# A change to a kernel

A Trainium2 kernel in raw Bass. Each change is traced through the code before it is run; then its result is given, and at the end why.

## The inputs

The reference program's inputs, by name, type and shape:

~~~text
x: float32 [3125, 64]
src: int32 [100000]
dst: int32 [100000]
edge_attr_64: float32 [100000, 64]
L0_gnn_Wq: float32 [64, 256]
L0_gnn_Wk: float32 [64, 256]
L0_gnn_Wv: float32 [64, 256]
L0_gnn_Wo: float32 [256, 64]
L0_gnn_gamma: float32 [64]
L0_gnn_beta: float32 [64]
L1_gnn_W0: float32 [3, 64, 64]
L1_gnn_b0: float32 [64]
L1_gnn_W1: float32 [3, 64, 64]
L1_gnn_b1: float32 [64]
L2_gnn_W1: float32 [64, 128]
L2_gnn_b1: float32 [128]
L2_gnn_ln_g: float32 [128]
L2_gnn_ln_b: float32 [128]
L2_gnn_W2: float32 [128, 64]
L2_gnn_b2: float32 [64]
L2_gnn_eps: float32 [1]
L3_gnn_fc_w: float32 [64, 64]
L3_gnn_attn_w: float32 [1, 128]
~~~

## The kernel

This version passes the check below. Parts that the changes do not touch are left out, as marked.

~~~python
from contextlib import ExitStack
import numpy as np
import concourse.bass as bass
import concourse.mybir as mybir
F32 = mybir.dt.float32
BF16 = mybir.dt.bfloat16
I32 = mybir.dt.int32
I16 = mybir.dt.int16
ALU = mybir.AluOpType
ACT = mybir.ActivationFunctionType
AX = mybir.AxisListType
P = 128
N = 3125
D = 64
E = 100000
H = 4
NB = -(-N // P)
NP = NB * P
LAST = N - (NB - 1) * P
TP = 125
T = 8
GE = TP * T
G = E // GE
W = 40
SUB = 16
# ... lines 26 to 32 left out
HK = KEYS // 2
# ... lines 34 to 41 left out
C2 = 40
# ... lines 43 to 47 left out
ROW = D + 2
# ... lines 49 to 58 left out
class Own:
    def __init__(self, eng, sem, base=0):
        self.eng, self.sem, self.base, self.n = eng, sem, base, 0
    def did(self, ins):
        ins.then_inc(self.sem, 1)
        self.n += 1
        return self.n
    def settle(self, step=None):
        self.eng.wait_ge(self.sem, self.base + (step or self.n))
    def step(self, ins):
        self.did(ins)
        self.settle()
def over(ap, shape):
    return ap.unsqueeze(2).to_broadcast(shape)
# ... lines 73 to 86 left out
def root(nc, st, b):
    return nc.scalar.activation(st[:, 3, 0:b], st[:, 2, 0:b], ACT.Sqrt)
def prepare(nc, I, S, sb, sem):
    B = S.A
    at = [0]
    def carve(cols, dt=F32):
# ... lines 93 to 95 left out
    X = carve(NB * D).rearrange("p (b f) -> p b f", b=NB)
    Hn = carve(NB * D).rearrange("p (b f) -> p b f", b=NB)
    tmp = carve(NB * D).rearrange("p (b f) -> p b f", b=NB)
# ... lines 99 to 101 left out
    rows = "p (c e) -> p c e"
# ... lines 103 to 110 left out
    HT = carve(NP)
# ... lines 112 to 119 left out
    with nc.Block() as block:
        @block.sync
        def _(sp):
# ... lines 123 to 142 left out
        def _(g):
            own = Own(g, q["ownp"])
            own.did(g.memset(S.ident[:, :], 0.0))
            g.iota(ramp, pattern=[[1, KEYS]], base=0, channel_multiplier=0).then_inc(q["const"], 1)
            g.iota(S.third[:, :], pattern=[[0, 1]], base=0, channel_multiplier=171).then_inc(q["const"], 1)
            for t in range(T):
                op = g.memset(offI[:, t:t + 1], OFF[t])
            op.then_inc(q["const"], 1)
            own.settle()
            g.affine_select(out=S.ident[:, :], in_=S.ident[:, :], compare_op=ALU.not_equal, fill=1.0, base=0,
                            pattern=[[-1, P]], channel_multiplier=1).then_inc(q["const"], 1)
        @block.vector
        def _(v):
# ... lines 156 to 176 left out
                v.sem_inc(q["var"], 1)
# ... lines 178 to 190 left out
        def _(act):
# ... lines 192 to 217 left out
        def _(pe):
# ... lines 219 to 253 left out
def order(nc, I, S, sb, sem):
    B = S.A
    at = [0]
    def carve(cols, dt=F32):
# ... lines 258 to 260 left out
    K = C2 * TC
    src, dst, hiI, pos, cbI = (carve(K, I32)[0:TP, :] for _ in range(5))
    hi = carve(K + TC)[0:TP, :]
    rank, main, over_, xa, xb, t1 = (carve(K)[0:TP, :] for _ in range(6))
# ... lines 265 to 284 left out
    offs, count1, c1 = carve(T), carve(4), carve(4)
# ... lines 286 to 301 left out
    with nc.Block() as block:
        @block.sync
        def _(sp):
            sp.dma_start(src.rearrange("p (c t) -> p c t", t=TC), I["src"].rearrange("(c p t) -> p c t", p=TP, t=TC)).then_inc(q["src"], 16)
            sp.dma_start(dst.rearrange("p (c t) -> p c t", t=TC), I["dst"].rearrange("(c p t) -> p c t", p=TP, t=TC)).then_inc(q["dst"], 16)
            sp.dma_start(dg[0:C2, :], I["dst"].rearrange("(g e) -> g e", g=C2)).then_inc(q["dgrp"], 16)
            sp.dma_start(dg1[0:G, :], I["dst"].rearrange("(g e) -> g e", g=G)).then_inc(q["dgrp1"], 16)
            sp.wait_ge(q["zero"], 1)
            sp.dma_start(S.zrow.unsqueeze(0), zrow[0:1, :]).then_inc(q["zrow"], 16)
            sp.wait_ge(q["d16"], 1)
            sp.dma_start(S.dst16.rearrange("(g e) -> g e", g=G), dg16[0:G, :]).then_inc(q["stored"], 16)
            sp.wait_ge(q["items1"], 1)
            sp.dma_start(S.items.rearrange("(p c) k -> p (c k)", p=P), item1.rearrange("p c k -> p (c k)")).then_inc(q["stored"], 16)
            sp.wait_ge(q["pairs"], 1)
            sp.dma_start(S.pairs.rearrange("(c p t) k -> p c (t k)", p=TP, t=TC),
                         pairs.rearrange("p (c t) k -> p c (t k)", t=TC)).then_inc(q["stored"], 16)
            sp.wait_ge(q["items"], 1)
            sp.dma_start(S.items2.rearrange("(p c) k -> p (c k)", p=P), item.rearrange("p c k -> p (c k)")).then_inc(q["stored"], 16)
            sp.wait_ge(q["pos"], 1)
            sp.dma_start(S.pos, pos).then_inc(q["stored"], 16)
            sp.wait_ge(q["stored"], 80)
        @block.scalar
        def _(act):
            act.wait_ge(q["zrow"], 16)
            n = OVB * ROW // ZL
            act.dma_start(S.sorted[0:OVB, :].rearrange("(n r) c -> n (r c)", n=n),
                          S.zrow.unsqueeze(0).to_broadcast([n, ZL])).then_inc(S.cleared, 16)
        @block.gpsimd
        def _(g):
# ... lines 331 to 363 left out
        def _(v):
# ... lines 365 to 447 left out
            v.sem_inc(q["rows"], 1)
# ... lines 449 to 491 left out
        def _(pe):
# ... lines 493 to 523 left out
def attend(nc, I, S, sb, sem):
    HT = T // 2
# ... lines 526 to 532 left out
    prod = sb("prod", [P, HT * H * D], F32)
    at = sb("at", [P, T, SUB], BF16)
# ... lines 535 to 545 left out
    key, top = (small[0:TP, k, 0:T] for k in range(2))
# ... lines 547 to 556 left out
    with nc.Block() as block:
        @block.sync
        def _(sp):
# ... lines 560 to 582 left out
        def _(g):
# ... lines 584 to 607 left out
        def _(v):
# ... lines 609 to 632 left out
            with v.Fori(0, pairs_of(v)) as j:
                for s in range(2):
# ... lines 635 to 644 left out
                    def products(hf):
                        v.wait_ge(q["scores"], 2 * i + hf + 1)
                        v.wait_ge(q["summed"], 2 * i + hf + 2)
                        for t in range(HT):
                            v.wait_ge(got[s][HT * hf + t], j * 16 + 16)
                        v.tensor_tensor(prod[0:TP, :].rearrange("p (t h f) -> p t h f", t=HT, h=H),
                                        S.ps[0:TP, hf * 1024:(hf + 1) * 1024].rearrange("p (t h f) -> p t h f", t=HT, h=H),
                                        hsrc[0:TP, s, HT * hf:HT * (hf + 1), :].unsqueeze(2).to_broadcast(four),
                                        ALU.mult).then_inc(q["scores_free"], 1)
# ... lines 654 to 657 left out
                    def add_counts(k):
                        part = S.Apad[:, 0:NB * NP].rearrange("p (b n) -> p b n", b=NB)[:, :, bass.ds(b + k * (W // 2), W // 2)]
                        seen = S.ps[:, 2048 + 512 * k:2048 + 512 * k + HK].rearrange("p (w b) -> p b w", b=NB)
# ... lines 661 to 705 left out
        def _(act):
# ... lines 707 to 714 left out
            def rows(n, s, seen):
# ... lines 716 to 741 left out
        def _(pe):
# ... lines 743 to 749 left out
            def weigh(n, s):
                pe.wait_ge(q["u_free"], n + 1)
                pe.wait_ge(q["ao"], n + 1)
                sums = S.ps[0:D, 3072:3072 + H * W]
                pe.matmul(sums, blank[:, 0:D], blank[:, 0:H * W], start=True, stop=False, skip_group_check=True)
                for t in range(T):
                    mm = pe.matmul(sums.rearrange("d (h w) -> d h w", h=H)[:, :, OFF[t]:OFF[t] + SUB], hsrc[0:TP, s, t, :],
                                   AO[0:TP, t, :, :], start=False, stop=(t == T - 1), skip_group_check=True)
                mm.then_inc(q["ao_free"], 1)
                pe.wait_ge(q["ao_free"], n + 2)
                pe.sem_inc(q["u"], 1)
# ... lines 761 to 769 left out
            with pe.Fori(0, n) as j:
                for s in range(2):
# ... lines 772 to 789 left out
                    for t in range(T):
                        pe.wait_ge(q["hot"], T * i + t + 1)
                        k0, k1 = OFF[t] * NB, OFF[t] * NB + SK
                        for k in range(2):
                            c0, c1 = max(k0, k * HK), min(k1, (k + 1) * HK)
# ... lines 795 to 811 left out
def linear_pe(nc, S, q, srcs, XT, weights, width):
    pe = nc.tensor
    K = srcs[0].shape[2]
# ... lines 815 to 838 left out
def spread(nc, I, S, sb, sem):
    f3 = [P, NB, D]
    flat = "p b f -> p (b f)"
    work = sb("w_work", [P, 6144], F32)
    view = lambda a, b: work[:, a:b]
    T0, T1, X = (view(k * NB * D, (k + 1) * NB * D).rearrange("p (b f) -> p b f", f=D) for k in range(3))
# ... lines 845 to 853 left out
    bias = sb("c_b", [P, 2, D], F32)
    zeros = sb("c_zeros", [P, SP3 * D], BF16)
    UN = 5
# ... lines 857 to 860 left out
    GN = 5
    WIDE = GN * P
    es = view(0, 2 * NB * ROW).rearrange("p (s b c) -> p s b c", s=2, b=NB)
# ... lines 864 to 884 left out
    mp = S.R[:, 1500:1500 + GN * SP3 * D].bitcast(BF16).rearrange("p (s b d f) -> p s b d f", s=2, b=GN, d=SP3)
    pidx = S.R[:, 1460:1462]
# ... lines 887 to 893 stand in the diff
    qr = {n: sem("r_" + n) for n in ("load0", "load1", "sc0", "sc1", "packed", "tail", "ready", "carrier", "acarrier")}
    qm = {n: sem("m_" + n) for n in (
# ... lines 896 to 902 stand in the diff
        return S.A[:, r * NP + c * P:r * NP + (c + 1) * P]
    def pairs_of(eng):
# ... lines 905 to 907 left out
    with nc.Block() as block:
        @block.sync
        def _(sp):
            sp.dma_start(T0, S.h0.rearrange("(b p) f -> p b f", p=P)).then_inc(q["h"], 16)
            sp.wait_ge(q["pads"], 1)
            sp.dma_start(X[:, 0:NB - 1, :], I["x"][0:(NB - 1) * P, :].rearrange("(b p) f -> p b f", p=P)).then_inc(q["x"], 16)
# ... lines 914 to 916 left out
            for k, (w, b) in enumerate(((I["L1_gnn_W0"], I["L1_gnn_b0"]), (I["L1_gnn_W1"], I["L1_gnn_b1"]))):
                sp.dma_start(Wc[:, k, :, :], w.rearrange("k i o -> i k o")).then_inc(qc["w"], 16)
                sp.dma_start(bias[:, k, :], b.unsqueeze(0).to_broadcast([P, D])).then_inc(qc["w"], 16)
            sp.wait_ge(S.cleared, 16)
            r = sp.value_load(S.ovn[0:1, 2:3], min_val=0, max_val=E)
            sp.dma_start(S.sorted[bass.ds(r + OVB, P), :], S.zrow[0:ROW].unsqueeze(0).to_broadcast([P, ROW])).then_inc(qr["tail"], 16)
            def half(c, hf):
                sp.dma_start(load[0:TP, hf, :, 0:D],
                             I["edge_attr_64"][bass.ds(c * CE, CE), :].rearrange("(p t) f -> p t f", t=TC)[:, hf * HALF:(hf + 1) * HALF, :]
                             ).then_inc(qr[f"load{hf}"], 16)
                sp.dma_start(pr[0:TP, hf, :, :],
                             S.pairs[bass.ds(c * CE, CE), :].rearrange("(p t) k -> p t k", t=TC)[:, hf * HALF:(hf + 1) * HALF, :]
                             ).then_inc(qr[f"load{hf}"], 16)
# ... lines 930 to 943 stand in the diff
            g.iota(rampI, pattern=[[1, P]], base=1, channel_multiplier=0).then_inc(qm["consti"], 1)
            g.iota(hiI, pattern=[[P, NB]], base=0, channel_multiplier=0).then_inc(qm["consti"], 1)
            g.iota(pidxI, pattern=[[0, 1]], base=0, channel_multiplier=1).then_inc(qm["consti"], 1)
            g.wait_ge(qr["tail"], 16)
            with g.Fori(0, C2) as c:
# ... lines 949 to 958 left out
            with g.Fori(0, rest_of(g)) as k:
                g.wait_ge(qm["oidx"], k + 1)
                g.sem_inc(qr["carrier"], 1)
                g.indirect_dma_start(out=ohg, out_offset=None, in_=S.h2[:, :],
                                     in_offset=bass.IndirectOffsetOnAxis(ap=oidx[:, 0:1], axis=0)).then_inc(qm["ohg"], 16)
        @block.tensor
        def _(pe):
            for b in range(NB):
                if b % 8 == 0 and b >= 16:
                    pe.wait_ge(q["hpt_free"], b // 8 - 1)
                mm = pe.transpose(S.ps[:, 3072 + 512 * (b // 8 % 2) + D * (b % 8):3072 + 512 * (b // 8 % 2) + D * (b % 8) + D],
# ... lines 970 to 976 stand in the diff
                for m in range(c):
                    pe.matmul(S.bank[n % 3 * 2][:, m * P:(m + 1) * P], block_at(i, j + m), S.identb[:, :], start=True, stop=True)
# ... lines 979 to 981 left out
            pe.wait_ge(q["back_v"], len(groups))
            pe.wait_ge(q["back_a"], len(groups))
# ... lines 984 to 1017 left out
            pe.sem_inc(qm["sc"], 2)
# ... lines 1019 to 1035 left out
            with pe.Fori(0, pairs_of(pe)) as jj:
                for s in range(2):
# ... lines 1038 to 1057 left out
                    def scatter(n):
# ... lines 1059 to 1065 left out
                        mm.then_inc(qm["sc"], 1)
# ... lines 1067 to 1070 left out
            with pe.Fori(0, rest_of(pe)) as k:
                pe.wait_ge(qm["omsg"], k + 1)
                for b in range(NB):
                    pe.wait_ge(qm["ob"], k * NB + b + 1)
# ... lines 1075 to 1080 stand in the diff
            act.wait_ge(q["var"], 1)
            root(nc, st, NB).then_inc(q["root"], 1)
            act.wait_ge(q["store"], 1)
            act.dma_start(S.xs.rearrange("(p b) f -> p b f", p=P), X).then_inc(q["stored"], 16)
            act.wait_ge(q["var2"], 1)
            root(nc, st, NB).then_inc(q["root2"], 1)
            for n in range(7):
                w = min(512, NP - 512 * n)
                act.wait_ge(q["row"], n + 1)
                act.copy(S.hpT[0:1, 512 * n:512 * n + w], S.bank[n % 6][0:1, 0:w]).then_inc(q["rowc"], 1)
            act.wait_ge(q["rdeg"], 1)
# ... lines 1092 to 1111 left out
            def bring(i, s, g, b):
                act.dma_start(spot[:, s, :], S.items2[bass.ds(i, 1), :].to_broadcast([P, 2])).then_inc(qm[f"spot{s}"], 16)
                act.dma_start(hw[:, s, :, :], S.h3[bass.ds(b, P)]).then_inc(qm[f"hw{s}"], 16)
                act.wait_ge(qr["ready"], g * 2 + 2)
                act.dma_start(es[:, s, :, :], S.sorted[bass.ds(g * SLOTS, SLOTS), :].rearrange("(p b) c -> p b c", p=P)).then_inc(qm[f"es{s}"], 16)
# ... lines 1117 to 1145 left out
        def _(v):
# ... lines 1147 to 1171 left out
            norm_steps(nc, own, T0, T0, T1, st, D, False, turn_of(q, "var", "root"))
            v.wait_ge(q["gam"], 32)
            v.wait_ge(q["x"], 32)
            row = lambda k: gam[:, k, :].unsqueeze(1).to_broadcast(f3)
# ... lines 1176 to 1178 left out
            v.sem_inc(q["store"], 1)
            norm_steps(nc, own, X, T0, T1, st, D, True, turn_of(q, "var2", "root2"))
            tb = T1.rearrange(flat).bitcast(BF16).rearrange("p (b n) -> p b n", n=P)
            wide = [P, NB - 1, P]
# ... lines 1183 to 1190 left out
            v.sem_inc(q["rdeg"], 1)
# ... lines 1192 to 1199 left out
            for c in range(2):
                for k, (src, out) in enumerate(((T0, T1), (T1, T2))):
# ... lines 1202 to 1205 left out
                    v.sem_inc(qc["ready"], 1)
                    sf = src.rearrange(flat)
                    of = out.rearrange(flat)
                    with v.Fori(0, NB // UN) as i:
                        mine = Own(v, p["own"], i * (UN * 3))
                        for m in range(UN):
                            b = i * UN + m
                            cols = bass.ds(i * (UN * D) + m * D, D)
# ... lines 1214 to 1230 left out
                    v.sem_inc(lins[c]["lin_used"], 1)
# ... lines 1232 to 1235 left out
            norm_steps(nc, own, T1, T0, T2, st, D, True, turn_of(qc, "var", "root"))
# ... lines 1237 to 1266 left out
            with v.Fori(0, pairs_of(v)) as jj:
                for s in range(2):
                    i = jj * 2 + s
                    for n in range(GN):
                        k = (5 * s + n) % 2
                        cols = slice(n * GN, (n + 1) * GN)
# ... lines 1273 to 1283 left out
                        v.tensor_tensor(mp[:, k, :, 2, :], msg[:, k, :, :], mp[:, k, :, 1, :], ALU.subtract).then_inc(qm["low"], 1)
# ... lines 1285 to 1287 left out
            v.sem_inc(qm["ob_free"], GN)
            REST = 9
            with v.Fori(0, rest_of(v)) as k:
# ... lines 1291 to 1303 left out
                for b in range(NB):
                    v.wait_ge(qm["ob_free"], k * NB + b + 1)
                    op = v.tensor_scalar(olo[:, b % GN, :], ramp1, own_hi[:, b:b + 1], None, ALU.is_equal).then_inc(qm["ob"], 1)
                v.wait_ge(qm["ob_free"], k * NB + NB + GN)
                v.sem_inc(qm["o_free"], 1)
                mine.step(v.tensor_copy(of[:, 1:2], of[:, 0:1]))
# ... lines 1310 to 1316 stand in the diff
    W1 = sb("l_w1", [D, 2 * D], F32)
    W2 = sb("l_w2", [2 * D, D], F32)
    rows = sb("l_rows", [P, 3, 2 * D], F32)
    b2 = sb("l_b2", [P, D], F32)
    eps = sb("l_eps", [P, 1], F32)
# ... lines 1322 to 1336 stand in the diff
            sp.dma_start(X, S.x2.rearrange(flat, p=P)).then_inc(q["x"], 16)
            sp.dma_start(W1[:, :], I["L2_gnn_W1"]).then_inc(q["w"], 16)
            sp.dma_start(W2[:, :], I["L2_gnn_W2"]).then_inc(q["w"], 16)
            for k, r in enumerate((I["L2_gnn_b1"], I["L2_gnn_ln_g"], I["L2_gnn_ln_b"])):
                sp.dma_start(rows[:, k, :], r.unsqueeze(0).to_broadcast([P, 2 * D])).then_inc(q["w"], 16)
            sp.dma_start(b2[:, :], I["L2_gnn_b2"].unsqueeze(0).to_broadcast([P, D])).then_inc(q["w"], 16)
# ... lines 1343 to 1354 stand in the diff
            pe.transpose(S.bank[0][0:D, 0:D], fc[:, :], S.ident[0:D, 0:D])
            pe.matmul(S.bank[1][0:D, 0:2], fc[:, :], att[:, :], start=True, stop=True).then_inc(q["fct"], 1)
            pe.wait_ge(q["in1"], 1)
            pe.wait_ge(q["w"], 96)
            linear_pe(nc, S, lins[0], [Hm], XT, [W1[:, :]], 2 * D)
            pe.wait_ge(q["in2"], 1)
            linear_pe(nc, S, lins[1], [Y], XT, [W2[:, :]], D)
# ... lines 1362 to 1369 stand in the diff
            act.copy(Wz[:, 0:D], S.bank[0][0:D, 0:D]).then_inc(q["wz"], 1)
            act.copy(Wz[:, D:D + 2], S.bank[1][0:D, 0:2]).then_inc(q["wz"], 1)
            linear_act(nc, S, lins[0], 1, D, XT)
            act.wait_ge(q["var"], 1)
            root(nc, st, NB).then_inc(q["root"], 1)
            linear_act(nc, S, lins[1], 1, 2 * D, XT)
# ... lines 1376 to 1383 stand in the diff
            v.wait_ge(q["h"], 32)
            own.step(v.scalar_tensor_tensor(Y[:, :, 0:D], Hm, eps[:, :], acc, ALU.mult, ALU.add))
            own.step(v.tensor_tensor(Hm, Hm, Y[:, :, 0:D], ALU.add))
            v.sem_inc(q["in1"], 1)
            v.wait_ge(q["w"], 96)
            for b in range(NB):
                v.wait_ge(lins[0]["lin"], b + 1)
                v.tensor_tensor(Y[:, b, :], S.bank[4 + b % 2][:, 0:2 * D], rows[:, 0, :], ALU.add).then_inc(lins[0]["lin_used"], 1)
            v.wait_ge(lins[0]["lin_used"], NB)
            def turn_of(var, done):
                def f():
                    v.sem_inc(q[var], 1)
                    v.wait_ge(q[done], 1)
                return f
            norm_steps(nc, own, Y, Y, tmp, st, 2 * D, False, turn_of("var", "root"))
            row = lambda k: rows[:, k, :].unsqueeze(1).to_broadcast([P, NB, 2 * D])
            own.step(v.tensor_tensor(tmp, tmp, row(1), ALU.mult))
            own.step(v.tensor_tensor(tmp, tmp, row(2), ALU.add))
            own.step(v.tensor_scalar(Y, tmp, 0.0, None, ALU.max))
            v.sem_inc(q["in2"], 1)
            v.wait_ge(q["x"], 16)
            own.step(v.tensor_tensor(X, X, b2[:, :].unsqueeze(1).to_broadcast(f3), ALU.add))
            for b in range(NB):
# ... lines 1407 to 1612 stand in the diff
            return lambda name, shape, dt: stack.enter_context(nc.sbuf_tensor(name, shape, dt))
        taken = []
        def sem(name):
            taken.append(nc.alloc_semaphore(name))
            return taken[-1]
        def dram(name, shape, dt=F32):
            return nc.dram_tensor(name, shape, dt, kind="Internal").ap()
        keep = sb_in(ctx)
        S = Shared()
        S.Apad = keep("A", [P, PAD + NB * NP], BF16)
        S.A = S.Apad[:, PAD:PAD + NB * NP]
        S.ident = keep("ident", [P, P], F32)
        S.identb = keep("identb", [P, P], BF16)
# ... lines 1626 to 1632 stand in the diff
        S.bank = [S.ps[:, 512 * k:512 * (k + 1)] for k in range(8)]
        S.items = dram("items", [P * IC, 2], I32)
        S.h0, S.xs, S.hs, S.x2, S.h2 = (dram(n, [NP, D]) for n in ("h0", "x1", "h1", "x2", "h2"))
        S.edges = dram("edge_table", [G, TP, 5, T])
        S.dst16 = dram("dst_rows", [E], I16)
        S.r3 = dram("r3", [NPW, SP3, H * D], BF16)
        S.h3 = dram("h3", [NP3, SP3, D], BF16)
        S.items2 = dram("items2", [P * IC2, 2], I32)
        S.pairs = dram("edge_pairs", [E, 2])
# ... lines 1642 to 1652 stand in the diff
                more = sb_in(layer0)
                S.Mo = more("Mo", [D, H * D], F32)
                S.ramp = more("ramp", [P, KEYS], I16)
                prepare(nc, I, S, None, sem)
                order(nc, I, S, None, sem)
                S.before = list(taken)
                taken.clear()
                with ExitStack() as scratch:
                    attend(nc, I, S, sb_in(scratch), sem)
# ... lines 1662 to 1671 stand in the diff
def kernel(**inputs):
    import numpy as _np
# ... lines 1674 to 1686 left out
~~~

## The check

Each version is built for the chip and then run in the instruction-level simulator with its race detector on. The run must end, and the outputs must be finite and agree with the reference within bounds. A version can fail by a data race, a semaphore race, a deadlock, NaN or inf, wrong values, a read of memory that it has not written, or a refusal by the build. The simulator fills memory that was never written with NaN and refuses most reads of bytes that still belong to an earlier tile. The race detector takes semaphore waits and drains, with what follows from them, as order. Queue order serves between TensorE's matmuls and transposes, except in the row-tile case below; on another engine it does not order a compute instruction's write after an earlier compute instruction's read, whatever the distance. It also counts as data races, when nothing orders them, two engines on one PSUM bank and 32-partition quadrant, reads included; two matmuls from different row tiles of one tiling mode into one bank and quadrant; and two Pool instructions in which different Q7 cores both read or both write the same 16 partitions, the cores being counted from each operand's start partition. A wait on an engine's compute instruction covers its earlier compute instructions. Most reads of SBUF or PSUM bytes last written under another tensor's name are refused, padding included.

## Change 1, to the kernel above

~~~diff
--- before.py
+++ after.py
@@ -887,7 +887,7 @@
     pidxI = view(5975, 5976).bitcast(I32)
     q = {n: sem("t_" + n) for n in (
         "x", "h", "gam", "own", "pair", "back_v", "back_a", "hpt", "hpt_free", "one", "var", "root", "turned",
-        "rdeg", "rootd", "store", "stored", "var2", "root2", "pads", "all", "row", "rowc")}
+        "rdeg", "rootd", "again", "store", "stored", "var2", "root2", "pads", "all", "row", "rowc")}
     qc = {n: sem("c_" + n) for n in ("w", "ready", "var", "root", "x", "xdone", "hdone", "stored", "blk", "zeros", "own")}
     props = [{n: sem(f"c_{n}{k}") for n in ("prod", "free", "own")} for k in range(4)]
     lins = [{n: sem(f"c_{n}{k}") for n in LINEAR} for k in range(2)]
@@ -896,7 +896,11 @@
         "es0", "es1", "hw0", "hw1", "spot0", "spot1", "const", "consti", "own", "own2", "dl", "bc", "oht", "hg", "x", "hi", "rem", "mid", "low", "lo",
         "sc", "cleared", "oes", "oidx", "ohg", "ob", "ob_free", "omsg", "o_free")}
     spans = [S.bank[k][:, 0:WIDE // 2].bitcast(BF16) for k in range(2)]
-    groups = [(i, j, min(4, NB - j)) for i in range(NB) for j in range(i + 1, NB, 4)]
+    groups = [(i, j, min(4, i - j)) for i in range(1, NB) for j in range(0, i, 4)]
+    kept = [sem(f"t_kept{k}") for k in range(5)]
+    KR = 5 * NP
+    AFTER = 23
+    TAKE = 2
     ACC = 2048
     acc = S.ps[:, ACC:ACC + NB * D].rearrange("p (b f) -> p b f", f=D)
     def block_at(r, c):
@@ -930,14 +934,26 @@
                 sp.dma_start(to[0:TP, hf, :], S.pos[:, bass.ds(c * TC + hf * HALF, HALF)]).then_inc(qr[f"load{hf}"], 16)
             for hf in range(2):
                 half(0, hf)
-            with sp.Fori(0, C2 - 1) as c:
+            def both(c):
                 for hf in range(2):
                     sp.wait_ge(qr[f"sc{hf}"], c * (16 * HALF) + 16 * HALF)
                     sp.sem_inc(qr["ready"], 1)
                     half(c + 1, hf)
+            def again(r):
+                sp.dma_start(S.A[:, bass.ds(r * NP, TAKE * NP)], S.counts[:, bass.ds(r * NP, TAKE * NP)]).then_inc(q["again"], 16)
+            with sp.Fori(0, AFTER) as c:
+                both(c)
+            sp.wait_ge(props[3]["prod"], NB)
+            with sp.Fori(0, NB // TAKE) as c:
+                both(c + AFTER)
+                again(c * TAKE)
+            with sp.Fori(AFTER + NB // TAKE, C2 - 1) as c:
+                both(c)
+            sp.dma_start(S.A[:, (NB - 1) * NP:NB * NP], S.counts[:, (NB - 1) * NP:NB * NP]).then_inc(q["again"], 16)
             for hf in range(2):
                 sp.wait_ge(qr[f"sc{hf}"], C2 * 16 * HALF)
                 sp.sem_inc(qr["ready"], 1)
+            sp.wait_ge(q["again"], 16 * (NB // TAKE + 1))
         @block.gpsimd
         def _(g):
             nc.clear_and_free_semaphores(S.done)
@@ -970,7 +986,10 @@
                                   S.hpT[:, b * P:(b + 1) * P], S.ident[0:D, 0:D])
                 if b % 8 == 7 or b == NB - 1:
                     mm.then_inc(q["hpt"], 1)
+            pe.wait_ge(kept[0], 16)
             for n, (i, j, c) in enumerate(groups):
+                if j == 0 and i % 5 == 0:
+                    pe.wait_ge(kept[i // 5], 16)
                 if n >= 3:
                     pe.wait_ge(q["back_v"], n - 2)
                     pe.wait_ge(q["back_a"], n - 2)
@@ -1075,6 +1094,8 @@
                     pe.matmul(acc[:, b, :], olo[:, b % GN, :], omsg, start=False, stop=False, skip_group_check=True).then_inc(qm["ob_free"], 1)
         @block.scalar
         def _(act):
+            for k in range(5):
+                act.dma_start(S.counts[:, k * KR:(k + 1) * KR], S.A[:, k * KR:(k + 1) * KR]).then_inc(kept[k], 16)
             for n, (i, j, c) in enumerate(groups):
                 act.wait_ge(q["pair"], n + 1)
                 act.copy(S.A[:, i * NP + j * P:i * NP + (j + c) * P], S.bank[n % 3 * 2 + 1][:, 0:c * P]).then_inc(q["back_a"], 1)
@@ -1310,7 +1331,7 @@
                 assert mine.n == REST
 def mlp(nc, I, S, sb, sem):
     f3 = [P, NB, D]
-    X, Hm = (sb(n, f3, F32)[:, :, :] for n in ("l_x", "l_h"))
+    X, Z, Hm = S.X[:, :, :], S.Z, sb("l_h", f3, F32)[:, :, :]
     Y, tmp = (sb(n, [P, NB, 2 * D], F32)[:, :, :] for n in ("l_y", "l_tmp"))
     st = sb("l_st", [P, 4, NB], F32)[:, :, :]
     XT = sb("l_XT", [P, 2, P], F32)
@@ -1322,15 +1343,12 @@
     fc = sb("l_fc", [D, D], F32)
     att = sb("l_att", [D, 2], F32)
     Wz = sb("l_wz", [D, D + 2], F32)
-    esT = sb("l_esT", [NB, P], F32)
     acc = S.ps[:, 2048:2048 + NB * D].rearrange("p (b f) -> p b f", f=D)
-    q = {n: sem("l_" + n) for n in ("x", "h", "w", "w3", "own", "var", "root", "in1", "in2", "in3", "store", "stored",
-                                    "fct", "wz", "var2", "root2", "es", "est", "estc")}
+    q = {n: sem("l_" + n) for n in ("x", "h", "w", "w3", "own", "var", "root", "in1", "in2", "in3", "fct", "wz", "var2", "root2")}
     lins = [{n: sem(f"l_{n}{k}") for n in LINEAR} for k in range(3)]
     with nc.Block() as block:
         @block.sync
         def _(sp):
-            by = "(b p) f -> p b f"
             flat = "(p b) f -> p b f"
             sp.dma_start(Hm, S.h2.rearrange(flat, p=P)).then_inc(q["h"], 16)
             sp.dma_start(eps[:, :], I["L2_gnn_eps"].unsqueeze(0).to_broadcast([P, 1])).then_inc(q["h"], 16)
@@ -1343,12 +1361,6 @@
             sp.dma_start(fc[:, :], I["L3_gnn_fc_w"]).then_inc(q["w3"], 16)
             with nc.allow_non_contiguous_dma(reason="128 values, once"):
                 sp.dma_start(att[:, :], I["L3_gnn_attn_w"].rearrange("o (k c) -> c (o k)", k=2)).then_inc(q["w3"], 16)
-            sp.wait_ge(q["store"], 1)
-            sp.dma_start(S.x3.rearrange(by, p=P), X).then_inc(q["stored"], 16)
-            sp.wait_ge(q["estc"], 1)
-            sp.dma_start(S.z.rearrange(flat, p=P), Y[:, :, 0:D + 2]).then_inc(q["stored"], 16)
-            sp.dma_start(S.es.rearrange("(b p) -> b p", p=P), esT[:, :]).then_inc(q["stored"], 16)
-            sp.wait_ge(q["stored"], 48)
         @block.tensor
         def _(pe):
             pe.wait_ge(q["w3"], 32)
@@ -1362,8 +1374,6 @@
             pe.wait_ge(q["in3"], 1)
             pe.wait_ge(q["wz"], 2)
             linear_pe(nc, S, lins[2], [Hm], XT, [Wz[:, :]], D + 2)
-            pe.wait_ge(q["es"], 1)
-            pe.transpose(S.bank[0][0:NB, 0:P], Y[:, :, D], S.ident[:, :]).then_inc(q["est"], 1)
         @block.scalar
         def _(act):
             act.wait_ge(q["fct"], 1)
@@ -1376,8 +1386,6 @@
             act.wait_ge(q["var2"], 1)
             root(nc, st, NB).then_inc(q["root2"], 1)
             linear_act(nc, S, lins[2], 1, D, XT)
-            act.wait_ge(q["est"], 1)
-            act.copy(esT[:, :], S.bank[0][0:NB, 0:P]).then_inc(q["estc"], 1)
         @block.vector
         def _(v):
             own = Own(v, q["own"])
@@ -1407,206 +1415,171 @@
                 v.wait_ge(lins[1]["lin"], b + 1)
                 v.tensor_tensor(X[:, b, :], X[:, b, :], S.bank[4 + b % 2][:, 0:D], ALU.add).then_inc(lins[1]["lin_used"], 1)
             v.wait_ge(lins[1]["lin_used"], NB)
-            v.sem_inc(q["store"], 1)
             norm_steps(nc, own, X, Hm, tmp[:, :, 0:D], st, D, True, turn_of("var2", "root2"))
             v.sem_inc(q["in3"], 1)
             for b in range(NB):
                 v.wait_ge(lins[2]["lin"], b + 1)
-                v.tensor_copy(Y[:, b, 0:D + 2], S.bank[4 + b % 2][:, 0:D + 2]).then_inc(lins[2]["lin_used"], 1)
+                v.tensor_copy(Z[:, b, :], S.bank[4 + b % 2][:, 0:D + 2]).then_inc(lins[2]["lin_used"], 1)
             v.wait_ge(lins[2]["lin_used"], NB)
-            v.sem_inc(q["es"], 1)
 def gat(nc, I, S, sb, sem, out):
-    CUT = [0, 7, 13, 19, NB]
+    BIG = 1e30
+    CUT = [0, 512, 1024, 1536, 2048, 2560, NP]
     NC = len(CUT) - 1
-    WIDE = 7 * P
-    qrow = sb("g_q", [P, NP], F32)
-    mask = sb("g_mask", [P, WIDE], F32)
-    prob = sb("g_prob", [P, NC, WIDE], F32)
-    Z = sb("g_z", [P, NB, D + 2], F32)
-    low = sb("g_low", [P, 2, WIDE], F32)
-    PT = sb("g_pt", [P, 3, 4 * P], F32)
-    xb = sb("g_x", [P, D], F32)
-    ob = sb("g_o", [P, D], F32)
-    c = sb("g_c", [P, 16], F32)
-    edc = sb("g_ed", [P, NB], F32)
+    BYPOOL = (1, 3, 5)
+    rows = sb("g_rows", [P, 2, NP], F32)
+    wide = sb("g_wide", [P, NP], F32)
+    sc = sb("g_s", [P, 2, NB], F32)
+    run, seen = rows[:, 0, :], rows[:, 1, :].bitcast(BF16).rearrange("p (s n) -> p s n", s=2)
+    r1, r2 = rows[:, 0, :], rows[:, 1, :]
+    oT = rows[0:D + 1, 0, :]
+    top, arg, ref, c1, c2 = (wide[:, k * NB:(k + 1) * NB] for k in range(5))
+    X, Z, A = S.X, S.Z, S.A
+    GR = -(-NB // 4)
     q = {n: sem("g_" + n) for n in (
-        "z", "es", "own", "own2", "clip", "clip_free", "prob", "weigh", "top", "top_free", "high", "pt", "ptc", "pt_used",
-        "num", "num_free", "x", "x_free", "ob", "ob_free", "out", "ready", "mid")}
-    def size(k):
-        return (CUT[k + 1] - CUT[k]) * P
-    GR = -(-NB // 4)
+        "start", "seen", "max", "turned", "top", "cols", "row1", "row2", "got1", "got2",
+        "y", "e", "weigh_v", "weigh_g", "used", "moved_a", "moved_v", "back", "done", "out", "own", "own2", "ownp")}
+    outs = [(0, 7), (7, 14), (14, 21), (21, NB)]
+    home = (7, 0, 1, 2)
+    def bank_of(n):
+        return S.ps[:, 512 * n:512 * n + min(512, NP - 512 * n)]
     with nc.Block() as block:
+        @block.scalar
+        def _(act):
+            for b in range(NB):
+                if b >= 2:
+                    act.wait_ge(q["max"], b)
+                nc.scalar.activation(seen[:, b % 2, :], A[:, b * NP:(b + 1) * NP], ACT.Copy, bias=-BIG / 2, scale=BIG).then_inc(q["seen"], 1)
+            for n in range(GR):
+                act.wait_ge(q["row1"], n + 1)
+                act.copy(r1[:, 512 * n:min(512 * n + 512, NP)], bank_of(n)).then_inc(q["got1"], 1)
+            for b in range(NB):
+                for k in range(NC):
+                    act.wait_ge(q["y"], b * NC + k + 1)
+                    part = wide[:, CUT[k]:CUT[k + 1]]
+                    nc.scalar.activation(part, part, ACT.Exp, bias=sc[:, 1, b:b + 1]).then_inc(q["e"], 1)
+            act.wait_ge(q["used"], NB * NC)
+            for n in (0, 2, 4, 6):
+                act.copy(oT[:, 512 * n:min(512 * n + 512, NP)], bank_of(n)[0:D + 1]).then_inc(q["moved_a"], 1)
+        @block.gpsimd
+        def _(g):
+            own = Own(g, q["ownp"])
+            for b in range(NB):
+                for k in BYPOOL:
+                    part = wide[:, CUT[k]:CUT[k + 1]]
+                    g.wait_ge(q["e"], b * NC + k + 1)
+                    own.step(g.tensor_scalar(part, part, BIG, None, ALU.min))
+                    g.tensor_tensor(part, part, A[:, b * NP + CUT[k]:b * NP + CUT[k + 1]], ALU.mult).then_inc(q["weigh_g"], 1)
+        @block.tensor
+        def _(pe):
+            pe.wait_ge(q["max"], NB + 1)
+            for n in range(GR):
+                for c in range(4 * n, min(4 * n + 4, NB)):
+                    mm = pe.transpose(S.bank[n][:, (c % 4) * P:(c % 4 + 1) * P], run[:, c * P:(c + 1) * P], S.ident[:, :])
+                mm.then_inc(q["turned"], 1)
+            pe.wait_ge(q["cols"], 1)
+            for n in range(GR):
+                for c in range(4 * n, min(4 * n + 4, NB)):
+                    mm = pe.transpose(S.bank[n][:, (c % 4) * P:(c % 4 + 1) * P], c1[:, c:c + 1].to_broadcast([P, P]), S.ident[:, :])
+                mm.then_inc(q["row1"], 1)
+            for n in range(GR):
+                if n >= 1:
+                    pe.wait_ge(q["got1"], n)
+                for c in range(4 * n, min(4 * n + 4, NB)):
+                    mm = pe.transpose(S.bank[(n + 7) % 8][:, (c % 4) * P:(c % 4 + 1) * P], c2[:, c:c + 1].to_broadcast([P, P]), S.ident[:, :])
+                mm.then_inc(q["row2"], 1)
+            pe.wait_ge(q["got1"], GR)
+            pe.wait_ge(q["got2"], GR)
+            by_g = by_v = 0
+            for b in range(NB):
+                for k in range(NC):
+                    if k in BYPOOL:
+                        by_g += 1
+                        pe.wait_ge(q["weigh_g"], by_g)
+                    else:
+                        by_v += 1
+                        pe.wait_ge(q["weigh_v"], by_v)
+                    for c in range(CUT[k], CUT[k + 1], 512):
+                        w = min(512, CUT[k + 1] - c)
+                        mm = pe.matmul(S.ps[0:D + 1, c:c + w], Z[:, b, 0:D + 1], wide[:, c:c + w],
+                                       start=(b == 0), stop=(b == NB - 1))
+                    mm.then_inc(q["used"], 1)
+            pe.wait_ge(q["moved_a"], 4)
+            pe.wait_ge(q["moved_v"], 3)
+            for n, (c0, c1_) in enumerate(outs):
+                for c in range(c0, c1_):
+                    mm = pe.transpose(S.bank[home[n]][:, (c - c0) * (D + 1):(c - c0 + 1) * (D + 1)], oT[:, c * P:(c + 1) * P],
+                                      S.ident[0:D + 1, 0:D + 1])
+                mm.then_inc(q["back"], 1)
+        @block.vector
+        def _(v):
+            v.memset(run, -BIG / 2).then_inc(q["max"], 1)
+            for b in range(NB):
+                v.wait_ge(q["seen"], b + 1)
+                v.wait_ge(q["max"], b + 1)
+                v.scalar_tensor_tensor(run, seen[:, b % 2, :], Z[:, b, D:D + 1], run,
+                                       ALU.min, ALU.max).then_inc(q["max"], 1)
+            own = Own(v, q["own"])
+            own.did(v.tensor_scalar(sc[:, 0, :], Z[:, :, D], 0.99, None, ALU.mult))
+            own.did(v.tensor_scalar(sc[:, 1, :], Z[:, :, D], 0.01, None, ALU.mult))
+            for n in range(GR):
+                c = min(4, NB - 4 * n)
+                v.wait_ge(q["turned"], n + 1)
+                own.did(v.tensor_reduce(top[:, 4 * n:4 * n + c], S.bank[n][:, 0:c * P].rearrange("p (c n) -> p c n", n=P), AX.X, ALU.max))
+            own.settle()
+            own.step(v.tensor_tensor(arg, top, Z[:, :, D + 1], ALU.add))
+            own.step(v.scalar_tensor_tensor(ref, arg, 0.01, arg, ALU.mult, ALU.max))
+            own.did(v.tensor_tensor(c1, Z[:, :, D + 1], ref, ALU.subtract))
+            own.step(v.scalar_tensor_tensor(c2, Z[:, :, D + 1], 0.01, ref, ALU.mult, ALU.subtract))
+            own.step(v.memset(Z[:, :, D], 1.0))
+            v.sem_inc(q["cols"], 1)
+            for n in range(GR):
+                v.wait_ge(q["row2"], n + 1)
+                v.tensor_copy(r2[:, 512 * n:min(512 * n + 512, NP)], S.bank[(n + 7) % 8][:, 0:min(512, NP - 512 * n)]).then_inc(q["got2"], 1)
+            v.wait_ge(q["got1"], GR)
+            v.wait_ge(q["got2"], GR)
+            def weigh(n):
+                b, k = n // NC, n % NC
+                if k in BYPOOL:
+                    return
+                part = wide[:, CUT[k]:CUT[k + 1]]
+                v.wait_ge(q["e"], n + 1)
+                v.scalar_tensor_tensor(part, part, BIG, A[:, b * NP + CUT[k]:b * NP + CUT[k + 1]], ALU.min, ALU.mult
+                                       ).then_inc(q["weigh_v"], 1)
+            for n in range(NB * NC):
+                b, k = n // NC, n % NC
+                if n >= NC:
+                    v.wait_ge(q["used"], n - NC + 1)
+                v.scalar_tensor_tensor(wide[:, CUT[k]:CUT[k + 1]], r1[:, CUT[k]:CUT[k + 1]], sc[:, 0, b:b + 1],
+                                       r2[:, CUT[k]:CUT[k + 1]], ALU.add, ALU.max).then_inc(q["y"], 1)
+                if n >= 2:
+                    weigh(n - 2)
+            weigh(NB * NC - 2)
+            weigh(NB * NC - 1)
+            v.wait_ge(q["used"], NB * NC)
+            for n in (1, 3, 5):
+                v.tensor_copy(oT[:, 512 * n:512 * n + 512], bank_of(n)[0:D + 1]).then_inc(q["moved_v"], 1)
+            den = sc.rearrange("p k b -> p (k b)")
+            tmp = wide[:, 0:NB * D].rearrange("p (b f) -> p b f", f=D)
+            for n, (a, z) in enumerate(outs):
+                own = Own(v, q["own2"], n * 5)
+                num = S.bank[home[n]][:, 0:(z - a) * (D + 1)].rearrange("p (c f) -> p c f", f=D + 1)
+                v.wait_ge(q["back"], n + 1)
+                own.step(v.tensor_scalar(den[:, a:z], num[:, :, D], 0.0, None, ALU.is_equal))
+                own.step(v.tensor_tensor(den[:, a:z], den[:, a:z], num[:, :, D], ALU.add))
+                own.step(v.reciprocal(den[:, a:z], den[:, a:z]))
+                own.step(v.tensor_tensor(tmp[:, a:z, :], num[:, :, 0:D], over(den[:, a:z], [P, z - a, D]), ALU.mult))
+                own.step(v.tensor_tensor(X[:, a:z, :], X[:, a:z, :], tmp[:, a:z, :], ALU.add))
+                v.sem_inc(q["done"], 1)
         @block.sync
         def _(sp):
-            sp.dma_start(qrow[:, :], S.es.unsqueeze(0).to_broadcast([P, NP])).then_inc(q["es"], 16)
-            sp.dma_start(Z[:, :, :], S.z.rearrange("(p b) f -> p b f", p=P)).then_inc(q["z"], 16)
-            with sp.Fori(0, NB - 1) as j:
-                sp.wait_ge(q["x_free"], j + 1)
-                sp.dma_start(xb[:, :], S.x3[bass.ds(j * P, P), :]).then_inc(q["x"], 16)
-                sp.wait_ge(q["ob"], j + 1)
-                sp.dma_start(out[bass.ds(j * P, P), :], ob[:, :]).then_inc(q["out"], 16)
-                sp.wait_ge(q["out"], j * 16 + 16)
-                sp.sem_inc(q["ob_free"], 1)
-            sp.wait_ge(q["x_free"], NB)
-            sp.dma_start(xb[:, :], S.x3[(NB - 1) * P:NP, :]).then_inc(q["x"], 16)
-            sp.wait_ge(q["ob"], NB)
-            sp.dma_start(out[(NB - 1) * P:N, :], ob[0:LAST, :]).then_inc(q["out"], 16)
-            sp.wait_ge(q["out"], NB * 16)
-        @block.vector
-        def _(v):
-            own = Own(v, q["own"])
-            v.sem_inc(q["x_free"], 1)
-            v.sem_inc(q["ob_free"], 1)
-            v.sem_inc(q["num_free"], 1)
-            v.sem_inc(q["high"], 2)
-            v.wait_ge(q["es"], 16)
-            own.step(v.tensor_reduce(c[:, 0:1], qrow[:, :], AX.X, ALU.min))
-            own.step(v.tensor_scalar(c[:, 1:2], c[:, 0:1], -1.0, 1.0, ALU.mult, ALU.add))
-            own.step(v.tensor_scalar(qrow[:, :], qrow[:, :], c[:, 1:2], None, ALU.add))
-            v.wait_ge(q["z"], 16)
-            own.step(v.tensor_scalar(edc[:, :], Z[:, :, D + 1], c[:, 1:2], None, ALU.subtract))
-            own.step(v.memset(Z[:, :, D], 1.0))
-            v.sem_inc(q["ready"], 1)
-            BOUND, END = 2 * NC + 6, 4
-            def greatest(mine, j, k):
-                a, n = CUT[k] * P, size(k)
-                mine.did(v.scalar_tensor_tensor(mask[:, 0:n], S.A[:, bass.ds(j * NP + a, n)], 1.0, qrow[:, a:a + n],
-                                                ALU.min, ALU.mult))
-                return lambda: mine.step(v.tensor_reduce(c[:, 4 + k:5 + k], mask[:, 0:n], AX.X, ALU.max))
-            def clip(j, k):
-                a, n = CUT[k] * P, size(k)
-                v.wait_ge(q["clip_free"], j * NC + k + 1)
-                v.tensor_scalar(prob[:, k, 0:n], qrow[:, a:a + n], c[:, 8:9], None, ALU.min).then_inc(q["clip"], 1)
-            def bound(mine, j):
-                v.wait_ge(q["top_free"], j + 1)
-                mine.did(v.tensor_copy(c[:, 11:12], edc[:, bass.ds(j, 1)]))
-                mine.step(v.tensor_reduce(c[:, 8:9], c[:, 4:4 + NC], AX.X, ALU.max))
-                mine.step(v.tensor_tensor(c[:, 12:13], c[:, 8:9], c[:, 11:12], ALU.add))
-                mine.step(v.scalar_tensor_tensor(c[:, 12:13], c[:, 12:13], 0.01, c[:, 12:13], ALU.mult, ALU.max))
-                mine.did(v.tensor_tensor(c[:, 9:10], c[:, 11:12], c[:, 12:13], ALU.subtract))
-                mine.step(v.scalar_tensor_tensor(c[:, 10:11], c[:, 11:12], 0.01, c[:, 12:13], ALU.mult, ALU.subtract))
-                v.sem_inc(q["top"], 1)
-                for k in range(NC - 1):
-                    clip(j, k)
-            def greater(j, k):
-                n = size(k)
-                v.wait_ge(q["prob"], j * NC + k + 1)
-                v.tensor_tensor(prob[:, k, 0:n], prob[:, k, 0:n], low[:, k % 2, 0:n], ALU.max).then_inc(q["high"], 1)
-            def finish(mine, j):
-                v.wait_ge(q["num"], j + 1)
-                num = S.bank[6]
-                mine.step(v.tensor_scalar(c[:, 12:13], num[:, D:D + 1], 0.0, None, ALU.is_equal))
-                mine.step(v.tensor_tensor(c[:, 13:14], num[:, D:D + 1], c[:, 12:13], ALU.add))
-                mine.step(v.reciprocal(c[:, 14:15], c[:, 13:14]))
-                v.wait_ge(q["x"], j * 16 + 16)
-                v.wait_ge(q["ob_free"], j + 1)
-                mine.step(v.scalar_tensor_tensor(ob[:, :], num[:, 0:D], c[:, 14:15], xb[:, :], ALU.mult, ALU.add))
-                v.sem_inc(q["num_free"], 1)
-                v.sem_inc(q["ob"], 1)
-                v.sem_inc(q["x_free"], 1)
-            mine = Own(v, q["own2"])
-            for k in range(NC):
-                reduced = greatest(mine, 0, k)
-                mine.settle()
-                reduced()
-            bound(mine, 0)
-            def weights(mine, j, last_block):
-                for k in range(NC):
-                    reduced = greatest(mine, j + 1, k)
-                    if k == 0:
-                        clip(j, NC - 1)
-                    greater(j, k)
-                    mine.settle()
-                    reduced()
-                    if k == 0 and last_block:
-                        finish(mine, j - 1)
-                bound(mine, j + 1)
-            weights(mine, 0, False)
-            with v.Fori(0, NB - 2) as j:
-                mine = Own(v, q["own2"], j * (BOUND + END) + 2 * BOUND)
-                weights(mine, j + 1, True)
-                assert mine.n == BOUND + END
-            mine = Own(v, q["own2"], NB * BOUND + (NB - 2) * END)
-            clip(NB - 1, NC - 1)
-            for k in range(NC):
-                greater(NB - 1, k)
-            finish(mine, NB - 2)
-            finish(mine, NB - 1)
-        @block.scalar
-        def _(act):
-            act.sem_inc(q["top_free"], 1)
-            act.wait_ge(q["ready"], 1)
-            def exponentials(j, k):
-                n = size(k)
-                if k == 0:
-                    act.wait_ge(q["top"], j + 1)
-                act.wait_ge(q["clip"], j * NC + k + 1)
-                act.wait_ge(q["high"], j * NC + k + 1)
-                nc.scalar.activation(low[:, k % 2, 0:n], prob[:, k, 0:n], ACT.Exp, bias=c[:, 10:11], scale=0.01).then_inc(q["mid"], 1)
-                act.wait_ge(q["mid"], j * NC + k + 1)
-                nc.scalar.activation(prob[:, k, 0:n], prob[:, k, 0:n], ACT.Exp, bias=c[:, 9:10]).then_inc(q["prob"], 1)
-            def bring(j, n0, n1):
-                for n in range(n0, n1):
-                    act.wait_ge(q["pt"], j * GR + n + 1)
-                    w = min(4, NB - 4 * n) * P
-                    act.copy(PT[:, n % 3, 0:w], S.bank[n % 4][:, 0:w]).then_inc(q["ptc"], 1)
-            def of_block(j, more):
-                exponentials(j, 1)
-                exponentials(j, 2)
-                bring(j, 0, 1)
-                exponentials(j, 3)
-                bring(j, 1, 3)
-                act.wait_ge(q["prob"], j * NC + NC)
-                act.sem_inc(q["top_free"], 1)
-                bring(j, 3, 4)
-                if more:
-                    exponentials(j + 1, 0)
-                bring(j, 4, GR)
-            assert NC == 4 and GR == 7
-            exponentials(0, 0)
-            with act.Fori(0, NB - 1) as j:
-                of_block(j, True)
-            of_block(NB - 1, False)
-        @block.gpsimd
-        def _(g):
-            with g.Fori(0, NB) as j:
-                for k in range(NC):
-                    a, n = CUT[k] * P, size(k)
-                    g.wait_ge(q["high"], j * NC + k + 3)
-                    g.tensor_tensor(prob[:, k, 0:n], prob[:, k, 0:n], S.A[:, bass.ds(j * NP + a, n)], ALU.mult).then_inc(q["weigh"], 1)
-        @block.tensor
-        def _(pe):
-            pe.sem_inc(q["clip_free"], NC)
-            pe.wait_ge(q["ready"], 1)
-            with pe.Fori(0, NB) as j:
-                def products(n):
-                    pe.wait_ge(q["ptc"], j * GR + n + 1)
-                    if n == 0:
-                        pe.wait_ge(q["num_free"], j + 1)
-                    for b in range(4 * n, min(4 * n + 4, NB)):
-                        mm = pe.matmul(S.bank[6][:, 0:D + 1], PT[:, n % 3, (b % 4) * P:(b % 4 + 1) * P], Z[:, b, 0:D + 1],
-                                       start=(b == 0), stop=(b == NB - 1))
-                    mm.then_inc(q["pt_used"], 1)
-                for n in range(GR):
-                    for b in range(4 * n, min(4 * n + 4, NB)):
-                        k = max(x for x in range(NC) if CUT[x] <= b)
-                        if b == CUT[k]:
-                            pe.wait_ge(q["weigh"], j * NC + k + 1)
-                        at = (b - CUT[k]) * P
-                        mm = pe.transpose(S.bank[n % 4][:, (b % 4) * P:(b % 4 + 1) * P], prob[:, k, at:at + P], S.ident[:, :])
-                    mm.then_inc(q["pt"], 1)
-                    if n >= 2:
-                        products(n - 2)
-                    done = sum(CUT[k + 1] <= 4 * n + 4 for k in range(NC)) - sum(CUT[k + 1] <= 4 * n for k in range(NC))
-                    if n == GR - 1:
-                        done = 1
-                    if done:
-                        pe.wait_ge(q["pt"], j * GR + n + 1)
-                        pe.sem_inc(q["clip_free"], done)
-                products(GR - 2)
-                products(GR - 1)
-                pe.wait_ge(q["pt_used"], j * GR + GR)
-                pe.sem_inc(q["num"], 1)
+            for n, (a, z) in enumerate(outs):
+                sp.wait_ge(q["done"], n + 1)
+                if z < NB:
+                    sp.dma_start(out[a * P:z * P, :].rearrange("(b p) f -> p b f", p=P), X[:, a:z, :]).then_inc(q["out"], 16)
+                else:
+                    sp.dma_start(out[a * P:(NB - 1) * P, :].rearrange("(b p) f -> p b f", p=P), X[:, a:NB - 1, :]).then_inc(q["out"], 16)
+                    sp.dma_start(out[(NB - 1) * P:N, :], X[0:LAST, NB - 1, :]).then_inc(q["out"], 16)
+            sp.wait_ge(q["out"], 16 * (len(outs) + 1))
 def build(nc, I, out):
     with ExitStack() as ctx:
         def sb_in(stack):
@@ -1626,7 +1599,6 @@
         S.count = keep("count", [1, 3], I32)
         S.third = keep("third", [P, 1], I32)
         S.thirdf = keep("thirdf", [P, 1], F32)
-        S.dinv = keep("dinv", [P, 3, NB], F32)
         S.ovn = keep("ovn", [1, 8], I32)
         S.cleared = nc.alloc_semaphore("cleared")
         S.ps = ctx.enter_context(nc.psum_tensor("ps", [P, 4096], F32))
@@ -1642,11 +1614,10 @@
         S.pos = dram("places", [TP, C2 * TC], I32)
         S.sorted = dram("sorted_edges", [SORTED, ROW])
         S.zrow = dram("zero_row", [ZL])
-        S.x3 = dram("x3", [NP, D])
-        S.z = dram("z", [NP, D + 2])
-        S.es = dram("es", [NP])
+        S.counts = dram("counts", [P, NB * NP], BF16)
         with ExitStack() as graph:
             S.R = sb_in(graph)("R", [P, NPW], F32)
+            S.dinv = sb_in(graph)("dinv", [P, 3, NB], F32)
             S.hpw = S.R[0:D, :]
             S.hpT = S.R[0:D, PAD:NPW]
             with ExitStack() as layer0:
@@ -1662,10 +1633,13 @@
                 S.done = list(taken)
             with ExitStack() as scratch:
                 spread(nc, I, S, sb_in(scratch), sem)
-        with ExitStack() as scratch:
-            mlp(nc, I, S, sb_in(scratch), sem)
-        with ExitStack() as scratch:
-            gat(nc, I, S, sb_in(scratch), sem, out)
+        with ExitStack() as tail:
+            S.X = sb_in(tail)("X", [P, NB, D], F32)
+            S.Z = sb_in(tail)("Z", [P, NB, D + 2], F32)
+            with ExitStack() as scratch:
+                mlp(nc, I, S, sb_in(scratch), sem)
+            with ExitStack() as scratch:
+                gat(nc, I, S, sb_in(scratch), sem, out)
 _INS = ['x', 'src', 'dst', 'edge_attr_64', 'L0_gnn_Wq', 'L0_gnn_Wk', 'L0_gnn_Wv', 'L0_gnn_Wo', 'L0_gnn_gamma',
         'L0_gnn_beta', 'L1_gnn_W0', 'L1_gnn_b0', 'L1_gnn_W1', 'L1_gnn_b1', 'L2_gnn_W1', 'L2_gnn_b1', 'L2_gnn_ln_g',
         'L2_gnn_ln_b', 'L2_gnn_W2', 'L2_gnn_b2', 'L2_gnn_eps', 'L3_gnn_fc_w', 'L3_gnn_attn_w']
~~~

### Trace

1. Hunks in order.
 - spread names: adds `q["again"]`, five `kept` semaphores, `KR = 5 * NP`, `AFTER = 23`, `TAKE = 2`; `groups` now walks the lower triangle.
 - spread sync: the 39-trip chunk loop is cut into three; DMAs `S.counts` -> `S.A`.
 - spread tensor: waits on `kept`. spread scalar: five DMAs `S.A` -> `S.counts`.
 - mlp: `X`, `Z` become `S.X`, `S.Z`; the stores to x3, z and es and the es transpose go.
 - gat: rewritten, with src on partitions and dst on columns.
 - build: `S.dinv` moves under `graph`; `S.counts` is added; `S.X`, `S.Z` live in `tail`.

2. Groups and the save. For i = 1..24, j steps by 4 below i, so the count sum of ceil(i/4) equals the old count. A pair touches blocks (i, j+m) and (j+m, i), all in block rows up to i. Is a row overwritten before it is saved? KR = 16000 columns is five block rows, so row i lies in chunk i//5. PE waits `kept[0]` first and `kept[i // 5]` at i = 5, 10, 15, 20 with j = 0. The scalar copy into `S.A` waits `q["pair"]`, hence on PE. The Vector side of the copy is not printed. All five chunks have been waited for by i = 20.

3. Chunk loop. Trips 0..22, then 23..34 through `both(c + AFTER)`, then 35..38: 39 in all. The c-based wait `c * (16 * HALF) + 16 * HALF` gets the true chunk number each time. Reloads: c = 0 takes block rows 0-1, c = 11 rows 22-23, then row 24. That is 13 DMAs and 208 increments; the wait is `16 * (NB // TAKE + 1)` = 208.

4. Do the reloads race with reads of A? Sync waits `props[3]["prod"]` at NB = 25. The last propagation handles 25 blocks (`NB // UN` trips of UN = 5). The increment itself is in left-out lines; one per block fits. PE reached it after every `kept` wait, so the DRAM copy has landed before it is read back. Can sync block for ever here? Its earlier weight and feature loads are already issued, and the es loads that need `ready` belong to the later edge stage. Nothing printed makes propagation need chunk 23.

5. Orientation. The old gat took block j of A as dst partitions with src columns after the in-place transposition. The saved form is therefore src partitions, dst columns. The new product `Z[:, b, 0:D + 1]` against `wide` contracts over src and yields [65, dst]. They agree.

6. mlp. X was stored to x3 while `norm_steps` ran, so `norm_steps` only reads it; X keeps its value for gat. Node b*128+p is X[p, b], as the old `by` store had it. Z is fully written, 66 columns for each of 25 blocks, before gat; the names X and Z persist. The removed waits served only the removed stores and es chain.

7. Space. A alone takes 160000 bytes plus PAD. Old gat: 12800+3584+14336+6600+7168+6144+256+256+64+100 = 51308, plus dinv 300 = 51608. New gat: X 6400 + Z 6600 + rows 25600 + wide 12800 + sc 200 = 51600. Rounded to 32 bytes it is 51648 against 51680. New mlp is 13000 + 36516 = 49516. These fit where the old ones did. Spread holds six more semaphores; their total is in left-out lines.

8. The gat maximum. `memset(run)` makes max 1; trip b waits max >= b+1 and leaves b+2. Scalar reuses `seen[:, b % 2]` at max >= b, which means trip b-2 is complete. min(seen, es) gives es on an edge and about -5e29 elsewhere. PE waits max 26. `r2` later overwrites `seen`, but Vector first waited `turned`, which follows max 26. The `memset(Z[:, :, D], 1.0)` follows `own.settle()` and the same chain, so no read of es is outrun.

9. Banks. `turned` and `row1` use banks 0..6; `row1` waits `cols`, after the reductions settled. `row2` n goes to bank (n+7)%8, so n = 0 takes bank 7; n >= 1 overwrites bank n-1 after `got1` n. Vector reads bank n-1 while scalar reads bank n or later. In the sums each bank has one accumulating region: chunk 5 (640 columns) splits into bank 5 (512) and bank 6 (128). Its `start` at b = 0 therefore clears no other group, by the zero-region rule of the Trainium skill's PSUM page.

10. Main loop, NC = 6. At n = 0 Vector writes y; at n = 2 it weighs chunk 0. At n = 6 it waits used 1, which needs only chunk 0. At n = 149 it waits used 144, that is chunk 143, with Vector's own weighing issued through 146. No cycle. Pool's min is settled before its multiply; PE waits the matching counter; the next y waits `used`. `wide`'s early use for c1 and c2 ends with `got1` and `got2` at 7.

11. Values. y + 0.01 es = max(es+ed, 0.01(es+ed)) - ref is the right logit. What happens to a dst with no in-edge? Columns 3125..3199 should be such. There top = -5e29, ref = -5e27, c1 and c2 about 5e27, and Exp overflows to inf. Both consumers apply `ALU.min` with BIG before multiplying by a zero count, giving 0, so no inf * 0 occurs and den becomes 1. The inf itself does exist in `wide`; whether the simulator objects to an intermediate inf is not shown. The stated demand is that outputs be finite.

12. Tail. Scalar copies banks 0, 2, 4, 6 and Vector 1, 3, 5 after used 150; PE waits 4 and 3. The back transposes use banks 7, 0, 1, 2 at up to 455 columns. Five own2 steps per group match the base n*5. Output: three DMAs plus two, 80 increments, wait 16*5 = 80; the last writes 53 rows.

13. Operands. Pool touches only SBUF; each Vector op has at most one PSUM tensor; all start at partition 0. `sc.rearrange` is called on the handle rather than on a slice; the programming model shows rearrange called on a tensor.

14. Weighing. Ordering and space close. The riskiest new access is the reload of A, closed by `sp.wait_ge(props[3]["prod"], NB)` as far as printed. The remaining hazards are the intermediate inf, which `ALU.min` clears before any product, and the handle rearrange. A pass is forecast, with E as the main alternative.

Verdict before the run: it passes the check (chance of passing: 63 in 100).

### Result

The version produced NaN or inf.

~~~text
NonfiniteError: dt.float32@g_wide_set+2560:[[3200, 128], [1, 640]]_acted has 9600 nonfinite elements, 11.71875%
~~~

## Trying a fix

Step 11 derived the inf and left its acceptance open. The message settles it: `g_wide` from 2560 is chunk 5 after `ACT.Exp`, and its 9600 elements are 128 partitions times the 75 padding columns 3125 to 3199. A repair must bound `arg` where no edge exists, before `Exp`; a floor on `top` covers both `c1` and `c2`.

~~~diff
--- before.py
+++ after.py
@@ -1527,5 +1527,5 @@
                 own.did(v.tensor_reduce(top[:, 4 * n:4 * n + c], S.bank[n][:, 0:c * P].rearrange("p (c n) -> p c n", n=P), AX.X, ALU.max))
             own.settle()
-            own.step(v.tensor_tensor(arg, top, Z[:, :, D + 1], ALU.add))
+            own.step(v.scalar_tensor_tensor(arg, top, 0.0, Z[:, :, D + 1], ALU.max, ALU.add))
             own.step(v.scalar_tensor_tensor(ref, arg, 0.01, arg, ALU.mult, ALU.max))
             own.did(v.tensor_tensor(c1, Z[:, :, D + 1], ref, ALU.subtract))
~~~

With `top` floored at 0, `ref` for a column without edges is of the size of its own logit, so `Exp` stays finite for moderate scores. Numerator and denominator share `ref`, so real columns keep their ratio. The operand list and the count of `own` steps are unchanged. Underflow would need strongly negative scores, and overflow on a non-edge of a real column would need a wide spread. Faults in the later blocks or the tail may have been hidden. Chance of passing: 77 in 100.

The patched version passed the check.

The run confirms that `ACT.Exp` no longer overflows on the check's data (its argument of about 5e27 was finite before too, but far too large) and that the check finds no second fault behind the inf; the patched version was not run on a chip. Bounding `arg` is one repair and not, as written above, the only one: a limit on the sum in `wide` before `Exp` would also keep the result finite (not run). The patch cures the fault for the check and adds no wait. It gives up the exact reference where a real column's maximum is negative; the shift cancels unless terms underflow. Starting `run` at 0.0 in `v.memset(run, -BIG / 2)` would set the same floor, but no run tested it.

## Why change 1 failed

The deciding rule is the stated check: its list of failures names NaN or inf without limiting it to outputs, and the run enforced it on the activation's output.

Before the change, `qrow` was shifted to be positive and multiplied by the count limited to 1, so an empty maximum was 0. `clip` then took `ALU.min` with that maximum before `Exp`.

A chip would likely be unharmed: `ALU.min` with BIG and a zero count turn an inf into 0 before PE reads it.

On a chip. Only the checker objects to this; by the code and the pages no harm to the result on a chip follows (not run).

The trace in hindsight. Step 11 went wrong after doing the right arithmetic. It called it "not shown" whether an intermediate inf is refused and fell back on "The stated demand is that outputs be finite." That leaves out the other demand of the check, which names NaN or inf as a failure of its own.

`ALU.min` was treated as closing the case, though it runs only after `Exp` has written into `wide`. The padding columns made the overflow certain on every schedule.

Step 14 repeated the error by counting the inf as cleared, and it ranked the reload of A as the riskiest access. It also kept the `sc.rearrange` call on the handle as a remaining hazard; the build accepted it, since the simulator ran. The patched version passed with the reload and that call unchanged.

To carry over. When a masked softmax is rewritten with a huge sentinel, follow an all-masked column through the exponential and see that its result is finite. A clamp after the exponential does not satisfy a check that rejects inf on the way.
